# A change to a kernel

A Trainium2 kernel in raw Bass for eight cores. Each change is traced through the code before it is run; then its result is given, and at the end why.

## The inputs

From the reference program:

~~~python
kernel_name = 'mk_seq_postln_d4_jaxref_r8_f7c715'
~~~

The reference program's inputs, by name, type and shape, before any split over the cores:

~~~text
L0_attn_x: float32 [4, 512, 128]
L0_attn_W_in: float32 [128, 512]
L0_attn_b_in: float32 [512]
L0_attn_conv_w: float32 [256, 1, 4]
L0_attn_conv_b: float32 [256]
L0_attn_A: float32 [256, 16]
L0_attn_C: float32 [256, 16]
L0_attn_Dp: float32 [256]
L0_attn_W_out: float32 [256, 128]
L0_attn_b_out: float32 [128]
L0_ffn_router_w: float32 [128, 8]
L0_ffn_router_bias: float32 []
L0_ffn_gate_w: float32 [8, 128, 64]
L0_ffn_up_w: float32 [8, 128, 64]
L0_ffn_down_w: float32 [8, 64, 128]
L0_ffn_s_gate_w: float32 [128, 256]
L0_ffn_s_up_w: float32 [128, 256]
L0_ffn_s_down_w: float32 [256, 128]
L1_attn_w_in: float32 [128, 128]
L1_attn_w_out: float32 [128, 128]
L1_attn_w_gate: float32 [128, 128]
L1_attn_b_gate: float32 [128]
L1_attn_log_decay: float32 [64]
L1_attn_frequency: float32 [64]
L1_attn_coupling: float32 [4, 16, 16]
L1_attn_w_mlp1: float32 [512, 128]
L1_attn_b_mlp1: float32 [512]
L1_attn_w_mlp2: float32 [128, 512]
L1_attn_b_mlp2: float32 [128]
L1_attn_ln1_g: float32 [128]
L1_attn_ln1_b: float32 [128]
L1_attn_ln2_g: float32 [128]
L1_attn_ln2_b: float32 [128]
L1_ffn_W_fc: float32 [512, 128]
L1_ffn_ln_w: float32 [512]
L1_ffn_ln_b: float32 [512]
L1_ffn_W_proj: float32 [128, 512]
L2_attn_wq: float32 [1024, 128]
L2_attn_bq: float32 [1024]
L2_attn_wk: float32 [1024, 128]
L2_attn_bk: float32 [1024]
L2_attn_wv: float32 [1024, 128]
L2_attn_bv: float32 [1024]
L2_attn_wo: float32 [128, 1024]
L2_attn_bo: float32 [128]
L2_ffn_W1: float32 [128, 512]
L2_ffn_b1: float32 [512]
L2_ffn_W2: float32 [512, 128]
L2_ffn_b2: float32 [128]
L3_attn_Wq: float32 [128, 128]
L3_attn_bq: float32 [128]
L3_attn_Wk: float32 [128, 128]
L3_attn_bk: float32 [128]
L3_attn_Wv: float32 [128, 128]
L3_attn_bv: float32 [128]
L3_attn_Wo: float32 [128, 128]
L3_attn_bo: float32 [128]
L3_attn_Wfc: float32 [128, 128]
L3_attn_bfc: float32 [128]
L3_attn_proj: float32 [16, 8]
L3_ffn_Wqkv: float32 [6, 128, 3072]
L3_ffn_q_scale: float32 [6, 64]
L3_ffn_k_scale: float32 [6, 64]
L3_ffn_Wo: float32 [6, 1024, 128]
L3_ffn_ln_g: float32 [6, 128]
L3_ffn_ln_b: float32 [6, 128]
L3_ffn_W1: float32 [6, 128, 682]
L3_ffn_b1: float32 [6, 682]
L3_ffn_W2: float32 [6, 341, 128]
L3_ffn_b2: float32 [6, 128]
~~~

## The kernel

This version passes the check below. Parts that the changes do not touch are left out, as marked.

~~~python
from contextlib import ExitStack, contextmanager
from functools import partial
import numpy as np
import concourse.bass as bass
from concourse import mybir
F32 = mybir.dt.float32
BF16 = mybir.dt.bfloat16
I32 = mybir.dt.int32
ALU = mybir.AluOpType
ACT = mybir.ActivationFunctionType
AX_X = mybir.AxisListType.X
ds = bass.ds
# ... lines 13 to 15 left out
B, L, D = 1, 512, 128
NT = L // P
LN_EPS = 1e-5
BANKS, BANK = 8, 512
FIRST_SEMAPHORES, END_SEMAPHORES = (110, 182), 256
MASKED = -1e30
LARGEST = 3e38
class Signals:
    def __init__(self, nc, ctx, stage, names, first, end):
        self.nums = []
        self.of = {}
        for i, n in enumerate(names.split()):
            assert first + i < end
            s = ctx.enter_context(nc.semaphore(f"{stage}_{n}", num=first + i))
            self.nums.append(s.num)
            self.of[n] = s
    def __getitem__(self, name):
        return self.of[name]
STAGES = ("rec", "moe", "eig", "tern", "att", "mlp", "rf", "lay")
@contextmanager
def stage(nc, name, signals):
    turn = STAGES.index(name) % 2
    first, end = FIRST_SEMAPHORES[turn], (*FIRST_SEMAPHORES, END_SEMAPHORES)[turn + 1]
    with ExitStack() as ctx:
        s = Signals(nc, ctx, name, signals, first, end)
        with nc.Block(no_gpsimd_drain=True) as block:
            yield block, s
        used = range(min(s.nums), max(s.nums) + 1)
        if name == STAGES[-1]:
            nc.all_engine_barrier(sems_to_clear=used)
        else:
            nc.gpsimd.sem_clear(used)
NORM_SIGNALS = " sum_ready stats_ready moments_ready eps_added rstd_ready"
class NormBuffers:
    def __init__(self, sb):
        self.r = sb("norm_sum", [P, NT, D])
        self.stats = sb("norm_stats", [P, NT, 6])
        self.moments = sb("norm_moments", [P, NT, 2])
        self.veps = sb("norm_veps", [P, NT])
        self.rstd = sb("norm_rstd", [P, NT])
WARM_START, WARM_MIX, WARM_CHECK, WARM_EXPERTS, WARM_NORM, WARM_GATE, WARM_LAYERS = 9, 2, 4, 16, 8, 18, 12
WARM_ROOTS, WARM_BARRIER, WARM_TERNARY, WARM_FEATURES, WARM_COPY = (6, 2), 3, 14, 10, 3
SOFT_EXPERTS, SOFT_RELU = 2, 1
ROOTS = ((0, NT - 2), (NT - 2, NT))
def vector_moments(e, s, nb, value, round_=0):
    for t in range(NT):
        e.wait_ge(s["sum_ready"], NT * round_ + t + 1)
        e.bn_stats(nb.stats[:, t], value(t)).then_inc(s["stats_ready"], 1)
    for t in range(NT):
        e.wait_ge(s["stats_ready"], NT * round_ + t + 1)
        e.bn_aggr(nb.moments[:, t], nb.stats[:, t]).then_inc(s["moments_ready"], 1)
def pool_rstd(e, s, nb, half, eps=LN_EPS, round_=0, scale=1.0):
# ... lines 68 to 73 stand in the diff
def vector_normalize(e, s, nb, value, out, round_=0, signal=None):
    for i, (first, end) in enumerate(ROOTS):
        e.wait_ge(s["rstd_ready"], len(ROOTS) * round_ + i + 1)
        for t in range(first, end):
            normed = e.tensor_scalar(out(t), value(t), nb.moments[:, t, 0:1], nb.rstd[:, t:t + 1], ALU.subtract, ALU.mult)
            if signal is not None:
                normed.then_inc(s[signal], 1)
E0 = 256
NS = 16
TAPS = 4
SCAN_STEPS = 8
NEWTON_STEPS = 7
CHECKED = NEWTON_STEPS - 2
NEWTON_TOLERANCE = 4e-6
ROWS = 32
PARTS0 = P // ROWS
STEPS0 = L // PARTS0
EC = E0 // P
def recurrence_stage(nc, ps, x_dram, xT_dram, x_all, W, C, CE, half, nb, next_xT, zeros, eg, ternary, ident_bf, mask_bf):
    with ExitStack() as ctx:
        sbl = lambda n, shape, dtype=F32: ctx.enter_context(nc.sbuf_tensor(n, shape, dtype))
        xT = sbl("r_xT", [P, TAPS - 1 + L])
        mixed = sbl("r_mixed", [P, EC, TAPS, ROWS])
        mix = sbl("r_mix", [P, TAPS * ROWS])
        tap_bias = sbl("r_tap_bias", [P, EC, TAPS])
        bias = sbl("r_bias", [P, EC, TAPS - 1 + STEPS0])
        taps = sbl("r_taps", [P, EC, TAPS])
        skip_bias = sbl("r_skip_bias", [P, EC])
        diagonal = sbl("r_diagonal", [P, EC, TAPS, P])
        down = sbl("r_down", [P, P])
        u_first = sbl("r_u_first", [P, 1])
        xp = sbl("r_xp", [P, EC, TAPS - 1 + L])
# ... lines 106 to 125 left out
        with stage(nc, "rec", names) as (block, s):
# ... lines 127 to 139 left out
            def _(e):
                def project(c):
                    e.matmul(ps[3 + c][:], W["L0_W_in"][:, c * P:(c + 1) * P], xT[:, TAPS - 1:], start=True, stop=True).then_inc(s["xp_psum"], 1)
                def gate(c, i):
                    half = slice(L // 2 * i, L // 2 * (i + 1))
                    mm = e.matmul(ps[6 + c][:, half], W["L0_W_in"][:, E0 + c * P:E0 + (c + 1) * P], xT[:, TAPS - 1:][:, half],
# ... lines 146 to 165 left out
                keep_warm(e, zeros, ps[7], WARM_START)
# ... lines 167 to 172 left out
                keep_warm(e, zeros, ps[7], WARM_MIX)
# ... lines 174 to 209 left out
                keep_warm(e, zeros, ps[6], WARM_CHECK)
# ... lines 211 to 283 left out
            def _(e):
# ... lines 285 to 290 left out
                e.preload_act_table_set("sigmoid_and_others")
                e.wait_ge(s["w_loaded"], 16)
                e.activation(powers.mag[:], W["L1_log_decay"], ACT.Sigmoid).then_inc(s["mag_ready"], 1)
                e.preload_act_table_set("trig_and_small")
# ... lines 295 to 300 left out
                for k in range(NEWTON_STEPS):
# ... lines 302 to 312 left out
                    elif k == CHECKED:
                        e.wait_ge(s["residual_ready"], CHECKED + 1)
                        e.activation(spare[:], residual[:], ACT.Square, scale=1.0 / NEWTON_TOLERANCE, accum_out=norm2[:]).then_inc(s["norm2_ready"], 1)
# ... lines 316 to 339 left out
                e.preload_act_table_set("exp_and_others")
                scalar_copy_next(e, s, next_xT, (ps[1], ps[2]))
            @block.gpsimd
            def _(e):
# ... lines 344 to 370 left out
                pool_rstd(e, s, nb, half)
# ... lines 372 to 386 left out
class PowerBuffers:
    def __init__(self, sb):
        self.phase, self.turns, self.rest, self.half, self.sq, self.sin, self.hold = (
            sb(f"pow_{k}", [P, CH]) for k in ("phase", "turns", "rest", "half", "sq", "sin", "hold"))
# ... lines 391 to 407 left out
def scalar_sines(e, s, b):
    e.wait_ge(s["rest_ready"], 1)
    e.activation(b.sin[:], b.rest[:], ACT.Sin).then_inc(s["sines_ready"], 1)
    e.activation(b.half[:], b.rest[:], ACT.Sin, scale=0.5).then_inc(s["sines_ready"], 1)
    e.preload_act_table_set("sigmoid_and_others")
# ... lines 413 to 417 left out
def vector_power(e, s, W, b, eg, step):
    if step == 0:
        e.wait_ge(s["sines_ready"], 2)
        e.tensor_tensor(b.sq[:], b.half[:], b.half[:], ALU.mult).then_inc(s["power_step"], 1)
# ... lines 422 to 455 left out
def pool_ternary(e, s, W, b):
    then = counted(e, s["ternary_step"])
    for i, name in enumerate(TERNARY):
# ... lines 459 to 484 left out
def scalar_copy_next(e, s, xT, banks, ln=None):
    for i, cols in enumerate((slice(0, (NT - 1) * P), slice((NT - 1) * P, L))):
# ... lines 487 to 489 left out
        else:
            e.activation(xT[:, cols], banks[i][:, cols], ACT.Identity, bias=ln[:, 1:2], scale=ln[:, 0:1])
def vector_finish(e, s, nb, y, x, x_all, relu=False, round_=0, signal=None):
    for step in range(NT + 2):
# ... lines 494 to 504 left out
        if step >= 2:
            t = step - 2
            e.wait_ge(s["stats_ready"], NT * round_ + t + 1)
            e.bn_aggr(nb.moments[:, t], nb.stats[:, t]).then_inc(s["moments_ready"], 1)
# ... lines 509 to 515 left out
def experts_stage(nc, ps, x_all, W, C, half, nb, xT, zeros, ternary, W_later, ident_bf):
    with ExitStack() as ctx:
# ... lines 518 to 542 left out
        with stage(nc, "moe", names) as (block, s):
# ... lines 544 to 600 left out
            def _(e):
                e.wait_ge(s["shifted"], 1)
                e.activation(ex[:], lg[:], ACT.Exp).then_inc(s["exp_ready"], 1)
                e.preload_act_table_set("silu_and_others")
# ... lines 605 to 610 left out
                e.preload_act_table_set("sigmoid_and_others")
                scalar_copy_next(e, s, xT, (ps[0], ps[3]), W["L1_ln1"])
            @block.vector
            def _(e):
# ... lines 615 to 668 left out
                for t in range(NT):
                    e.tensor_scalar(x_all[:, t], nb.r[:, t], nb.moments[:, t, 0:1], own_rstd[:, t:t + 1], ALU.subtract, ALU.mult)
            @block.gpsimd
            def _(e):
                e.tensor_copy(pair_bf[:], C["pair_of_expert"][0:PARTS * NE]).then_inc(s["pair_ready"], 1)
                pool_ternary(e, s, W, ternary)
                pool_rstd(e, s, nb, half, eps=LN_EPS * LN_EPS, scale=1 + LN_EPS)
                e.tensor_scalar(own_eps[:], nb.moments[:, :, 1], LN_EPS, None, ALU.add).then_inc(s["own_eps"], 1)
                e.wait_ge(s["own_eps"], 1)
                e.tensor_tensor(own_rstd[:], own_eps[:], half.to_broadcast([P, NT]), ALU.pow).then_inc(s["own_rstd"], 1)
def eigen_stage(nc, ps, x_all, W, C, half, nb, xT, zeros, eg):
    with ExitStack() as ctx:
# ... lines 681 to 690 left out
        HALF_L, HALF_N, HALF_T = L // 2, NCH // 2, NT // 2
# ... lines 692 to 697 left out
        tiles = lambda i: slice(HALF_T * i, HALF_T * (i + 1))
# ... lines 699 to 702 left out
        with stage(nc, "eig", names) as (block, s):
            @block.tensor
            def _(e):
                for i in range(2):
                    for which, name in enumerate(("L1_w_in", "L1_w_in_swapped")):
# ... lines 708 to 716 left out
                    e.matmul(swapped(i), C["swap"], flat(dd[:, chunks(i)]), start=True, stop=True).then_inc(s["swap2_psum"], 1)
                for i in range(2):
                    for k, part in enumerate((z, z2)):
                        e.wait_ge(s["sin_ready" if k else "cos_ready"], i + 1)
                        for t in range(HALF_T):
                            mm = e.matmul(joined(i)[:, t * P:(t + 1) * P], flat(part[:])[:, HALF_L * i + t * P:HALF_L * i + (t + 1) * P], eg.joined[:],
                                          start=(k == t == 0), stop=(k == 1), skip_group_check=True)
                    mm.then_inc(s["h_psum"], 1)
                keep_warm(e, zeros, ps[0], WARM_GATE)
                tensor_turn(e, lambda t: xn[:, t], ps[0], C["ident"], s["xT_psum"], s["xn_ready"])
                e.wait_ge(s["xT_ready"], 1)
                for c in range(HC):
                    if c >= 2:
                        e.wait_ge(s["mlp_ready"], c - 1)
                    e.matmul(ps[1 + c % 2][:], W["L1_w_mlp1"][:, c * P:(c + 1) * P], xT[:], start=True,
                             stop=True).then_inc(s["mlp_psum"], 1)
                for c, t in contraction_order(HC):
                    if t == 0:
                        e.wait_ge(s["mlp_ready"], c + 1)
                    mm = e.matmul(out[t], hid[:, c, t * P:(t + 1) * P], W["L1_w_mlp2"][:, c * P:(c + 1) * P], start=(c == 0),
                                  stop=(c == HC - 1), skip_group_check=True)
                    if c == HC - 1:
                        mm.then_inc(s["out_psum"], 1)
                tensor_turn_next(e, s, x_all, (ps[0], ps[7]), ps[1], C["ident"], zeros)
            @block.scalar
            def _(e):
                e.wait_ge(s["gate_psum"], 1)
                e.activation(gate[:].rearrange("p t d -> p (t d)"), ps[3][:], ACT.Sigmoid).then_inc(s["gate_ready"], 1)
                e.preload_act_table_set("silu_and_others")
                e.wait_ge(s["xT_psum"], 1)
                ln = W["L1_ln2"]
                e.activation(xT[:], ps[0][:], ACT.Identity, bias=ln[:, 1:2], scale=ln[:, 0:1]).then_inc(s["xT_ready"], 1)
# ... lines 749 to 754 stand in the diff
                e.sem_inc(s["sum_ready"], NT)
                for i in range(2):
                    e.wait_ge(s["beta_psum"], i + 1)
                    e.tensor_tensor(z[:, chunks(i)], chunked(beta(i, 0)), bc(eg.cos[:]), ALU.mult).then_inc(s["turned_in"], 1)
                    e.tensor_tensor(z2[:, chunks(i)], chunked(beta(i, 1)), bc(eg.minus_sin[:]), ALU.mult).then_inc(s["turned_in"], 1)
                    e.wait_ge(s["turned_in"], 2 * (i + 1))
                    e.tensor_tensor(z[:, chunks(i)], z[:, chunks(i)], z2[:, chunks(i)], ALU.add).then_inc(s["z_ready"], 1)
                    e.wait_ge(s["z_ready"], i + 1)
                    e.tensor_tensor_scan(flat(dd[:, chunks(i)])[:, ::-1], flat(eg.decay[:, chunks(i)]), flat(z[:, chunks(i)])[:, ::-1], 0.0,
                                         ALU.mult, ALU.add).then_inc(s["d_ready"], 1)
                for i in range(2):
                    e.wait_ge(s["d_ready"], i + 1)
                    e.tensor_tensor(z[:, chunks(i)], dd[:, chunks(i)], bc(eg.cos[:]), ALU.mult).then_inc(s["c_half"], 1)
                    e.wait_ge(s["c_half"], i + 1)
                    if i == 1:
                        e.tensor_tensor(z[:, HALF_N:HALF_N + 1, 0], chunked(beta(0, 0))[:, HALF_N - 1:, CH - 1], z[:, HALF_N:HALF_N + 1, 0], ALU.add)
                    first = z[:, HALF_N * i + 1:HALF_N * (i + 1), 0]
                    e.tensor_tensor(first, chunked(beta(i, 0))[:, 0:HALF_N - 1, CH - 1], first, ALU.add).then_inc(s["cos_ready"], 1)
                for i in range(2):
                    e.wait_ge(s["swap2_psum"], i + 1)
                    e.tensor_tensor(z2[:, chunks(i)], chunked(swapped(i)), bc(eg.sin[:]), ALU.mult).then_inc(s["sin_ready"], 1)
                e.wait_ge(s["gate_ready"], 1)
                for i in range(2):
                    e.wait_ge(s["h_psum"], i + 1)
                    half_gate = gate[:, tiles(i)].rearrange("p t d -> p (t d)")
                    e.tensor_tensor(half_gate, half_gate, joined(i), ALU.mult).then_inc(s["gated"], 1)
                    e.wait_ge(s["gated"], i + 1)
                    e.tensor_tensor(x1[:, tiles(i)], gate[:, tiles(i)], x_all[:, tiles(i)], ALU.add).then_inc(s["x1_ready"], 1)
                    e.wait_ge(s["x1_ready"], i + 1)
                    for t in range(HALF_T * i, HALF_T * (i + 1)):
                        e.bn_stats(nb.stats[:, t], x1[:, t]).then_inc(s["stats_ready"], 1)
                    for t in range(HALF_T * i, HALF_T * (i + 1)):
                        e.wait_ge(s["stats_ready"], t + 1)
                        e.bn_aggr(nb.moments[:, t], nb.stats[:, t]).then_inc(s["moments_ready"], 1)
# ... lines 789 to 791 left out
                e.tensor_tensor(x1[:], x1[:], xb[:], ALU.add).then_inc(s["x1_ready"], 1)
                e.wait_ge(s["x1_ready"], 3)
                vector_finish(e, s, nb, lambda t: out[t], lambda t: x1[:, t], x_all, round_=1, signal="x_normed")
            @block.gpsimd
            def _(e):
                e.tensor_tensor(xb[:], x_all[:], W["L1_b_mlp2"].unsqueeze(1).to_broadcast([P, NT, D]), ALU.add).then_inc(s["xb_ready"], 1)
                for r in range(2):
                    pool_rstd(e, s, nb, half, round_=r)
def ternary_stage(nc, ps, x_all, W, C, half, nb, xT, zeros):
    HC = HID3 // P
    with ExitStack() as ctx:
        sbl = lambda n, shape: ctx.enter_context(nc.sbuf_tensor(n, shape, F32))
        h = sbl("ter_h", [P, NT, HID3])
        hT = sbl("ter_hT", [P, HC, L])
        names = "h_psum h_normed hT_psum hT_ready" + BATCH_SIGNALS + NEXT_SIGNALS
        with stage(nc, "tern", names) as (block, s):
            @block.tensor
            def _(e):
                for t in range(NT):
                    e.matmul(ps[1 + t][:], xT[:, t * P:(t + 1) * P], W["L1f_W_fc"], start=True,
                             stop=True).then_inc(s["h_psum"], 1)
                keep_warm(e, zeros, ps[0], WARM_TERNARY)
                for c in range(HC):
                    if c >= 2:
                        e.wait_ge(s["hT_ready"], c - 1)
                    tensor_turn(e, lambda t: h[:, t, c * P:(c + 1) * P], ps[5 + c % 2], C["ident"], s["hT_psum"], s["h_normed"])
                for c, t in contraction_order(HC):
                    if t == 0:
                        e.wait_ge(s["hT_ready"], c + 1)
                    mm = e.matmul(ps[1 + t][:, 0:D], hT[:, c, t * P:(t + 1) * P], W["L1f_W_proj"][:, c * P:(c + 1) * P],
                                  start=(c == 0), stop=(c == HC - 1), skip_group_check=True)
                    if c == HC - 1:
                        mm.then_inc(s["out_psum"], 1)
# ... lines 825 to 831 stand in the diff
                for c in range(HC):
                    e.wait_ge(s["hT_psum"], c + 1)
                    e.activation(hT[:, c], ps[5 + c % 2][:], ACT.Identity, bias=W["L1f_ln_b"][:, c:c + 1],
                                 scale=W["L1f_ln_w"][:, c:c + 1]).then_inc(s["hT_ready"], 1)
                scalar_copy_next(e, s, xT, (ps[0], ps[5]))
            @block.vector
            def _(e):
                vector_moments(e, s, nb, lambda t: h[:, t])
                vector_normalize(e, s, nb, lambda t: h[:, t], lambda t: h[:, t], signal="h_normed")
                e.wait_ge(s["h_normed"], NT)
                vector_finish(e, s, nb, lambda t: ps[1 + t][:, 0:D], lambda t: x_all[:, t], x_all, round_=1, signal="x_normed")
            @block.gpsimd
            def _(e):
                pool_rstd(e, s, nb, half)
                pool_rstd(e, s, nb, half, round_=1)
H4, DK4 = 16, 64
PAIRS4 = H4 // 2
SCALE4 = DK4 ** -0.5
QUADS4 = PAIRS4 // 2
STEPS4 = ((0, (0, 1)), (1, (0, 1)), (2, (0,)), (2, (1,)), (3, (0,)), (3, (1,)))
PLACES4 = (0, 4, 8, 10, 12, 14)
PROB_BUFFERS, TURNED_BUFFERS = 8, 8
PER_QUAD = {"S": 6, "M": 6, "R": 6, "T": 12, "E": 12, "D": 12, "C": 12, "V": 4, "O": 2}
ORDER4 = {
    "tensor":
        ("q_even 0", "V-8", "T-19", "S-6", "T-18", "y0 -2", "S-5", "T-17", "k_odd 0", "y3 -2", "T-16", "V-7", "T-15", "y2 -2",
         "k_even 0", "S-4", "v1 0", "T-14", "V-6", "T-13", "S-3", "T-12", "y1 -2", "v0 0", "T-11", "S-2", "T-10", "V-5",
         "q_odd 1", "T-9", "S-1", "T-8",),
    "scalar":
        ("E-19", "C-24", "D-22", "D-20", "rope 0", "E-18", "E-17", "C-22", "D-19", "C-21", "E-16", "D-17", "C-20", "E-15",
         "E-14", "E-13", "C-18", "D-15", "C-17", "E-12", "C-16", "E-11", "C-15", "E-10", "C-14", "E-9", "E-8", "C-13",),
    "vector":
        ("R-6", "D-13", "M-4", "k_even 0", "R-5", "R-4", "k_first 0", "M-3", "C-11", "v1 0", "D-9", "M-2", "R-3", "O-3",
# ... lines 865 to 879 left out
def causal_stage(nc, ps, x_all, W, C, half, nb, xT, zeros, banks, ident_bf, mask_bf, prefetch):
# ... lines 881 to 886 left out
    for engine in ("scalar", "vector", "gpsimd"):
# ... lines 888 to 898 left out
    with ExitStack() as ctx:
# ... lines 900 to 910 left out
        with stage(nc, "att", names) as (block, s):
# ... lines 912 to 954 left out
            def divide(e, u):
                p, i = divmod(u, 2)
                e.wait_ge(s["rsum_ready"], p + 1)
                for n in range(len(step_of(p)[2])):
                    to, part = place(p, i, n), prob[:, u % PROB_BUFFERS, head_cols(p, n)]
                    if e is nc.scalar:
                        done = e.activation(part, part, ACT.Copy, scale=rs[:, to:to + 1])
# ... lines 962 to 991 left out
            def _(e):
# ... lines 993 to 1002 left out
                def scores(p):
# ... lines 1004 to 1012 left out
                    for n, pair in enumerate(pairs):
# ... lines 1014 to 1069 left out
            def _(e):
                def exponentials(u):
# ... lines 1072 to 1075 left out
                    for n in range(len(step_of(p)[2])):
                        to = place(p, i, n)
                        act = e.activation(prob[:, u % PROB_BUFFERS, head_cols(p, n)], S(p, i)[:, head_cols(p, n)], ACT.Exp, bias=nmx[:, to:to + 1],
                                           scale=SCALE4, accum_out=sm[:, to:to + 1])
# ... lines 1080 to 1092 left out
            def _(e):
                def take(item):
# ... lines 1095 to 1101 left out
                    which, odd = HALVES.index(what) // 2, HALVES.index(what) % 2
# ... lines 1103 to 1140 left out
            def _(e):
# ... lines 1142 to 1149 left out
                pool_rstd(e, s, nb, half)
HID5 = 512
def relu_stage(nc, ps, x_all, W, C, half, nb, xT, zeros):
    HC = HID5 // P
    with ExitStack() as ctx:
# ... lines 1155 to 1158 left out
        with stage(nc, "mlp", names) as (block, s):
# ... lines 1160 to 1186 left out
            def _(e):
                e.tensor_tensor(xb[:], x_all[:], W["L2f_b2"].unsqueeze(1).to_broadcast([P, NT, D]), ALU.add).then_inc(s["xb_ready"], 1)
                pool_rstd(e, s, nb, half)
# ... lines 1190 to 1194 left out
def features_stage(nc, ps, x_all, W, C, half, nb, xT, zeros, second, x_win, x_in):
    HF = FEATS // P
    with ExitStack() as ctx:
# ... lines 1198 to 1216 left out
        with stage(nc, "rf", names) as (block, s):
# ... lines 1218 to 1222 left out
            def _(e):
# ... lines 1224 to 1268 left out
                    for m in range(HF):
                        mm = e.matmul(ps[6 + t // 2][:, (t % 2) * WK:(t % 2 + 1) * WK], fT[:, m, t * P:(t + 1) * P], bd[:, m],
                                      start=(m == 0), stop=(m == HF - 1))
                mm.then_inc(s["ratio_psum"], 1)
                for t in range(NT):
                    e.matmul(out[t], C["ones"][0:1, :], W["L3_bfc"][0:1, :], start=True, stop=False, skip_group_check=True)
                keep_warm(e, zeros, ps[1], WARM_COPY)
                e.wait_ge(s["o_ready"], 2)
                tensor_turn(e, lambda t: o[:, t], ps[0], C["ident"], s["oT_psum"])
                keep_warm(e, zeros, ps[6], WARM_COPY)
                e.wait_ge(s["oT_ready"], 1)
                e.matmul(ps[1][:], W["L3_Wo"], oT[:], start=True, stop=True).then_inc(s["h_psum"], 1)
                keep_warm(e, zeros, ps[6], WARM_COPY)
                e.wait_ge(s["hT_ready"], 1)
                for t in range(NT):
                    e.matmul(out[t], hT[:, t * P:(t + 1) * P], W["L3_Wfc"], start=False, stop=True, skip_group_check=True).then_inc(s["out_psum"], 1)
                keep_warm(e, zeros, ps[0], WARM_LAYERS)
            @block.scalar
            def _(e):
                for n, w in enumerate((1, 0)):
                    e.wait_ge(s["t_ready"], n + 1)
                    e.activation(sq[:, w], t_[:, w], ACT.Square).then_inc(s["sq_ready"], 1)
                e.wait_ge(s["v_psum"], 1)
                e.activation(v1[:, :, 0:D], ps[3][:].rearrange("p (t d) -> p t d", d=D), ACT.Copy).then_inc(s["v_ready"], 1)
                for n in range(4):
                    w, j = parts[n]
                    e.wait_ge(s["less_max"], n + 1)
                    x = f[:, w, 2 * j:2 * j + 2]
                    e.activation(x, x, ACT.Exp).then_inc(s["exp_ready"], 1)
                for m in range(HF):
                    e.wait_ge(s["fT_psum"], m + 1)
                    e.activation(fT[:, m], ps[4 + m][:], ACT.Copy).then_inc(s["fT_ready"], 1)
                e.wait_ge(s["oT_psum"], 1)
# ... lines 1302 to 1307 stand in the diff
                for n, (w, name) in enumerate(((1, "k"), (0, "q"))):
                    e.wait_ge(s["proj_psum"], n + 1)
                    e.tensor_scalar(t_[:, w], ps[1 + w][:], W[f"L3_b{name}"], DN6, ALU.add, ALU.mult).then_inc(s["t_ready"], 1)
                def maxima(n, w):
                    for j in range(2):
                        e.wait_ge(s["td_psum"], 2 * n + j + 1)
                        e.tensor_reduce(mx[:, w, 2 * H6 * j:2 * H6 * (j + 1)], heads(td(w, j)[:]), AX_X,
                                        ALU.max).then_inc(s["max_ready"], 1)
                    e.wait_ge(s["diag_psum"], n + 1)
                    e.tensor_scalar(dg[:, w], diag(w)[:, 0:NT * H6], 0.5, None, ALU.mult).then_inc(s["diag_ready"], 1)
                def subtract(n):
                    w, j = parts[n]
                    cols = slice(2 * H6 * j, 2 * H6 * (j + 1))
                    e.wait_ge(s["offset_ready"], 2 - w)
                    e.tensor_tensor(f[:, w, 2 * j:2 * j + 2].rearrange("p t (h m) -> p (t h) m", m=M6), heads(td(w, j)[:]),
                                    less[:, w, cols].unsqueeze(2).to_broadcast(wide), ALU.subtract).then_inc(s["less_max"], 1)
                def finish(n):
                    w, j = parts[n]
                    x = f[:, w, 2 * j:2 * j + 2]
                    e.wait_ge(s["exp_ready"], n + 1)
                    e.tensor_scalar(x, x, EPS6, RATIO6, ALU.add, ALU.mult).then_inc(s["f_ready"], 1)
                maxima(0, 1)
                e.wait_ge(s["max_ready"], 2)
                e.tensor_reduce(kmx[:], mx[:, 1].rearrange("p (t h) -> p h t", h=H6), AX_X, ALU.max).then_inc(s["ktok_ready"], 1)
                e.wait_ge(s["kT_psum"], 1)
                e.tensor_reduce(kall[:], ps[1][0:H6, 0:P], AX_X, ALU.max).then_inc(s["kall_ready"], 1)
                e.wait_ge(s["kall_ready"], 1)
                e.tensor_scalar(kdiag[:], C["ident"][0:H6, 0:H6], kall[:], None, ALU.mult).then_inc(s["kdiag_ready"], 1)
                e.wait_ge(s["diag_ready"], 1)
                e.wait_ge(s["kmax_psum"], 1)
                e.tensor_tensor(less[:, 1].rearrange("p (t h) -> p t h", h=H6), ps[1][:, P:P + H6].unsqueeze(1).to_broadcast([P, NT, H6]),
                                dg[:, 1].rearrange("p (t h) -> p t h", h=H6), ALU.add).then_inc(s["offset_ready"], 1)
                subtract(0)
# ... lines 1341 to 1377 left out
            def _(e):
                pool_rstd(e, s, nb, half)
# ... lines 1380 to 1387 left out
QK_SCALE = 8.0
# ... lines 1389 to 1407 left out
class LayerBuffers:
    def __init__(self, nc, ctx, first_weights):
# ... lines 1410 to 1432 left out
        self.seed = sbl("lay_seed", [P, 2 * H7])
# ... lines 1434 to 1448 left out
        self.moments = sbl("lay_moments", [P, 2])
        self.veps = sbl("lay_veps", [P, 1])
        self.rstd = sbl("lay_rstd", [P, 1])
    def w(self, layer, name):
        return self.weights[layer % WEIGHT_BUFFERS][:, self.at[name]]
ORDER = {
    "tensor":
        ("oT0 -3", "x -1", "oT1 -3", "k0 -1", "k1 -1", "q1 -1", "q0 -1", "out -3", "kT0 -2", "v1 -1", "qT0 -2", "shift -3",
         "kT1 -2", "qT1 -2", "S-4", "S-3", "mlpT -3", "v0 -1", "gate -3", "T-4", "value -3", "T-3", "V-4", "V-3", "mlp -3",),
    "scalar":
        ("v1 -1", "qT0 -2", "kT1 -2", "seed -1", "qT1 -2", "mlpT -3", "E-4", "v0 -1", "E-3", "gate -3", "oT0 -2", "x 0",
         "oT1 -2", "k0 0", "k1 0", "square_k 0", "q0 0", "q1 0", "weights -2", "square_q 0", "kT0 -1",),
    "vector":
        ("normalize_k -2", "normalize_q -2", "turned_k -1", "squares_k -1", "out -3", "squares_q -1", "moments -3",
         "turned_q -1", "normalize -3", "M-4", "M-3", "R-4", "C-4", "R-3", "C-3", "value -3", "D-4", "D-3", "mlp -3",
         "newton -1", "add_q -1",),
    "gpsimd":
        ("straight_q 1", "bias -1", "table 2", "add_k 1", "rstd 0", "straight_k 2",),
}
UNIT_ITEMS = "SMERTCVD"
HALVED = ("q", "k", "v", "qT", "kT", "oT")
WARM_COLUMNS = 256
WARM_FIRST = {"k0": 8, "kT0": 3, "mlpT": 4, "oT0": 1, "q1": 5, "qT0": 3, "qT1": 5, "v0": 16, "v1": 10, "value": 4}
WARM = {"gate": 2, "k0": 2, "value": 6}
WARM_LAST = {"gate": 2, "k0": 2, "kT0": 5, "mlp": 15, "mlpT": 23, "out": 8, "qT0": 6, "shift": 6}
def work_of(engine):
    for n in range(-2, TILES + 3):
        for item in ORDER[engine]:
            if item[0] in UNIT_ITEMS:
                u = NG * n + int(item[1:])
                if 0 <= u < UNITS7:
                    yield item[0], 0, u
            else:
                what, d = item.split()
# ... lines 1483 to 1488 stand in the diff
             "log_ready seed_ready step0_ready step1_ready rnorm_ready normed_k normed_q s_psum max_ready shifted prob_ready sum_ready rsum_ready probT_psum probT_ready "
             "v_psum divided own0 own1 next0 next1 xg_ready xgb_ready stats_ready moments_ready "
             "eps_added rstd_ready table_ready early0 early1 later0 later1 "
             "whole_ready whole_stats whole_moments whole_eps whole_rstd whole_normed stored")
    heads = lambda ap: ap.rearrange("p (h d) -> p h d", d=DK7)
    part_of = {"q": slice(0, INNER7), "k": slice(INNER7, 2 * INNER7)}
    heads_of = {"q": slice(0, H7), "k": slice(H7, 2 * H7)}
    SLOT = {}
# ... lines 1497 to 1503 stand in the diff
    loads_of = lambda layer: (layer + layer % 2) // 2
    OWN, NEXT = 16 * (2 * WINDOWS - 1) * 2, 16 * 2
    with stage(nc, "lay", names) as (block, s):
        S = lambda u, odd: ps[2 + 2 * (u % 2) + odd]
        def both(u, cols):
            return banks[:, 2 + 2 * (u % 2):4 + 2 * (u % 2), cols].rearrange("p o (j k) -> p o j k", j=GP)
        def bank(slot):
            return ps[(0, 1, 7)[SLOT[slot] % 3]]
        def read_signal(slot):
            return s[f"slot{SLOT[slot] % 3}_read"]
        waited = {}
        def is_news(e, name, value):
            news = value > waited.get((e.engine, name), 0)
            if news:
                waited[e.engine, name] = value
            return news
        def wait_free(e, slot):
            if is_news(e, SLOT[slot] % 3, SLOT[slot] // 3):
                e.wait_ge(read_signal(slot), SLOT[slot] // 3)
        def wait_full(e, slot):
            if is_news(e, "full", SLOT[slot] + 1):
                e.wait_ge(s["slot_full"], SLOT[slot] + 1)
        def wait_read(e, slot):
            if is_news(e, SLOT[slot] % 3, SLOT[slot] // 3 + 1):
                e.wait_ge(read_signal(slot), SLOT[slot] // 3 + 1)
        def copy_out(e, out, src):
            return e.activation(out, src, ACT.Copy) if e is nc.scalar else e.tensor_copy(out, src)
        def take_copy(e, slot):
            what, i, n = slot
            src = bank(slot)
            if what == "v":
                if n >= 2:
# ... lines 1536 to 1617 left out
        def _(e):
# ... lines 1619 to 1625 left out
            def fill(slot):
# ... lines 1627 to 1634 left out
                elif what in ("q", "k", "v"):
                    c = 2 * "qkv".index(what) + i
# ... lines 1637 to 1732 left out
            for slot in work_of("tensor"):
# ... lines 1734 to 1739 left out
        def _(e):
            def take(slot):
# ... lines 1742 to 1749 left out
                elif what in ("q", "k"):
                    if n >= RAW_BUFFERS and TAKEN[what, i, n] < TAKEN[what, 1 - i, n]:
# ... lines 1752 to 1757 left out
                elif what == "mlpT":
                    e.activation(lb.xgT[:], src[:, 0:P], ACT.Identity, bias=W(n, "ln")[:, 1:2], scale=W(n, "ln")[:, 0:1]).then_inc(read_signal(slot), 1)
            def gelu(n):
                slot = ("gate", 0, n)
                e.preload_act_table_set("gelu_and_others")
                wait_full(e, slot)
                if n >= 1:
                    wait_full(e, ("mlp", 0, n - 1))
                for c in range(HC7):
                    i = e.activation(lb.hid[:, c], bank(slot)[:, c * P:(c + 1) * P], ACT.Gelu, bias=W(n, "b1")[:, HC7 + c:HC7 + c + 1])
                i.then_inc(read_signal(slot), 1)
                e.preload_act_table_set("natural_log_exp_and_others")
            def exponentials(u):
                e.wait_ge(s["shifted"], u + 1)
                if u >= 2:
                    e.wait_ge(s["probT_psum"], u - 1)
                    e.wait_ge(s["sum_ready"], u - 1)
                e.activation(lb.prob[:, u % 2].rearrange("p j o k -> p (j o k)"), lb.scores[:, u % 2].rearrange("p j o k -> p (j o k)"), ACT.Exp,
                             scale=QK_SCALE).then_inc(s["prob_ready"], 1)
            def seed(n):
                e.wait_ge(s["norm2_ready_k"], n + 1)
                e.wait_ge(s["norm2_ready_q"], n + 1)
                e.activation(lb.ln[:], lb.norm2[:, n % QK_BUFFERS], ACT.Ln).then_inc(s["log_ready"], 1)
                e.wait_ge(s["log_ready"], n + 1)
                if n >= 1:
                    e.wait_ge(s["rnorm_ready"], n)
                e.activation(lb.seed[:], lb.ln[:], ACT.Exp, scale=-0.5).then_inc(s["seed_ready"], 1)
            def load(layer, early):
                cols = slice(0, EARLY_WIDTH) if early else slice(EARLY_WIDTH, LAYER_WIDTH)
                e.dma_start(lb.weights[layer % 2][:, cols], layers_dram[layer][:, cols]).then_inc(s[f"{'early' if early else 'later'}{layer % 2}"], 16)
            def weights(n):
                layer = layer_of(n)
                if layer >= 1 and layer + 1 < DEPTH:
                    wait_read(e, ("mlp", 0, n - WT))
                    load(layer + 1, False)
                if layer + 2 < DEPTH:
                    wait_full(e, max(((what, i, n) for what in "qkv" for i in range(2)), key=SLOT.get))
                    e.wait_ge(s["table_ready"], 4 * (layer + 1))
# ... lines 1796 to 1803 stand in the diff
                elif what == "weights":
                    if at(n) == WT - 1:
                        weights(n)
                elif what == "gate":
                    gelu(n)
                elif what == "seed":
                    seed(n)
                elif what.startswith("square"):
                    square(e, what[-1], n)
                else:
                    take(slot)
        @block.vector
        def _(e):
            def squares(what, n):
                e.wait_ge(s[f"sq_ready_{what}"], n + 1)
                e.tensor_reduce(lb.ss[:, n % QK_BUFFERS, heads_of[what]], heads(lb.sq[:, part_of[what]]), AX_X, ALU.add).then_inc(s[f"squares_ready_{what}"], 1)
                e.wait_ge(s[f"squares_ready_{what}"], n + 1)
                e.tensor_scalar(lb.norm2[:, n % QK_BUFFERS, heads_of[what]], lb.ss[:, n % QK_BUFFERS, heads_of[what]], 1e-24, None,
                                ALU.max).then_inc(s[f"norm2_ready_{what}"], 1)
            def newton(n):
                k = n % QK_BUFFERS
                e.wait_ge(s["seed_ready"], n + 1)
                e.scalar_tensor_tensor(lb.step[:, 0], lb.seed[:], -0.5, lb.norm2[:, k], ALU.mult, ALU.mult).then_inc(s["step0_ready"], 1)
                e.wait_ge(s["step0_ready"], n + 1)
                e.tensor_tensor(lb.step[:, 1], lb.step[:, 0], lb.seed[:], ALU.mult).then_inc(s["step1_ready"], 1)
                e.wait_ge(s["step1_ready"], n + 1)
                e.scalar_tensor_tensor(lb.rn[:, k], lb.step[:, 1], 1.5, lb.seed[:], ALU.add, ALU.mult).then_inc(s["rnorm_ready"], 1)
            def moments(n):
                slot = ("shift", 0, n)
                wait_full(e, slot)
                e.bn_stats(lb.stats[:], bank(slot)[:, 0:D]).then_inc(s["stats_ready"], 1)
                e.wait_ge(s["stats_ready"], n + 1)
                e.bn_aggr(lb.moments[:], lb.stats[:]).then_inc(s["moments_ready"], 1)
            def normalize(n):
                slot = ("shift", 0, n)
                e.wait_ge(s["rstd_ready"], n + 1)
                if n >= 1:
                    wait_full(e, ("mlpT", 0, n - 1))
                e.tensor_scalar(lb.xs[:], bank(slot)[:, 0:D], lb.moments[:, 0:1], lb.rstd[:], ALU.subtract, ALU.mult).then_inc(read_signal(slot), 1)
# ... lines 1843 to 1868 left out
            def whole(t):
# ... lines 1870 to 1873 left out
                e.bn_aggr(nb.moments[:, t], nb.stats[:, t]).then_inc(s["whole_moments"], 1)
            def whole_normalize(t):
                e.wait_ge(s["whole_rstd"], t + 1)
                e.tensor_scalar(x_win[:, t], nb.r[:, t], nb.moments[:, t, 0:1], nb.rstd[:, t:t + 1], ALU.subtract,
# ... lines 1878 to 1895 left out
                if u >= 2:
                    wait_full(e, ("oT", u % NG, (u - 2) // NG))
                e.tensor_tensor(lb.o[:, u % 2].rearrange("p j o d -> p o j d"), both(u, slice(GP * KEYS7, 2 * GP * KEYS7)),
                                lb.rs[:, u % 4].rearrange("p j o -> p o j").unsqueeze(3).to_broadcast([P, 2, GP, DK7]), ALU.mult).then_inc(s["divided"], 1)
            e.memset(lb.zeros[:], 0.0).then_inc(s["zeroed"], 1)
            e.memset(lb.xT[HALF:, 0:1], 0.0).then_inc(s["zeroed"], 1)
            e.memset(lb.kT[:, :, 0:WIN], 0.0).then_inc(s["zeroed"], 1)
            e.tensor_copy(lb.ident[:], C["ident"]).then_inc(s["masks_ready"], 1)
            e.tensor_copy(lb.mask[:].rearrange("p m k -> p (m k)"), late["band_masks"]).then_inc(s["masks_ready"], 1)
            for i in range(2):
                e.memset(lb.blocks[DK7 * i:DK7 * i + WIN, 0, 0], 0.0).then_inc(s["zeroed"], 1)
            own = {"straight": straight, "turned": turned, "add": rotate, "normalize": normalize_heads}
            for slot in work_of("vector"):
                what, i, n = slot
                if what in UNIT_ITEMS:
                    {"M": maxima, "C": partial(copy_turned, e), "R": sums, "D": divide}[what](n)
                elif what[:-2] in own:
                    own[what[:-2]](e, what[-1], n)
                elif what[:-2] == "squares":
                    squares(what[-1], n)
                elif what in ("moments", "normalize", "newton"):
                    {"moments": moments, "normalize": normalize, "newton": newton}[what](n)
                else:
                    take(slot)
            for t in range(WT):
                whole_normalize(t)
        @block.gpsimd
        def _(e):
            def table(layer):
                wait_early(e, layer)
                for i, name in enumerate(("q_scale", "q_scale_rolled", "k_scale", "k_scale_rolled")):
                    plain = late["rope7"][:, i * LW // 2:(i + 1) * LW // 2].rearrange("p (t d) -> p t d", d=DK7)
                    e.tensor_tensor(lb.table[:, layer % 2, i], plain, lb.w(layer, name).unsqueeze(1).to_broadcast([P, WT, DK7]),
# ... lines 1929 to 1937 stand in the diff
                    wait_read(e, ("mlp", 0, n - 2))
                e.tensor_tensor(lb.xgb[:, n % 2], lb.xg[:, n % 2], W(n, "b2"), ALU.add).then_inc(s["xgb_ready"], 1)
            for what, i, n in work_of("gpsimd"):
                if what == "table":
                    if at(n) == 0:
                        table(layer_of(n))
                elif what in ("rstd", "bias"):
                    {"rstd": rstd, "bias": bias}[what](n)
                else:
                    {"add": partial(rotate, e), "turned": partial(turned, e), "straight": partial(straight, e), "square": partial(square, e),
                     "normalize": partial(normalize_heads, e)}[what[:-2]](what[-1], n)
            for t in range(WT):
                e.wait_ge(s["whole_moments"], t + 1)
                e.tensor_scalar(nb.veps[:, t:t + 1], nb.moments[:, t, 1:2], LN_EPS, None, ALU.add).then_inc(s["whole_eps"], 1)
                e.wait_ge(s["whole_eps"], t + 1)
                e.tensor_tensor(nb.rstd[:, t:t + 1], nb.veps[:, t:t + 1], half, ALU.pow).then_inc(s["whole_rstd"], 1)
class Packed:
    def __init__(self, nc, ctx, name, layout, dram, first=()):
        self.width = sum(w for _, w in layout)
        self.all = ctx.enter_context(nc.sbuf_tensor(name + "_sb", [P, self.width], F32))
        self.dram = dram
        self.at = {}
        self.ends = []
        o = 0
        for n, w in layout:
            self.at[n] = (o, w)
            o += w
            if n in first:
                self.ends.append(o)
    def __getitem__(self, name):
        o, w = self.at[name]
        return self.all[:, o:o + w]
class Names:
# ... lines 1971 to 1974 left out
def build(nc, a, layouts):
    with ExitStack() as ctx:
# ... lines 1977 to 1982 left out
        nb = NormBuffers(sb)
        half = C["minus_half"]
# ... lines 1985 to 1989 left out
        with ExitStack() as early:
# ... lines 1991 to 1996 left out
            with ExitStack() as first:
# ... lines 1998 to 2000 left out
                recurrence_stage(nc, ps, a["L0_attn_x"], a["L0_attn_xT"], x_all, W, C, CE, half, nb, xT, zeros, eg, ternary, ident_bf, mask_bf)
                args = (nc, ps, x_all, W, CC, half, nb, xT, zeros)
# ... lines 2003 to 2005 left out
            args = (nc, ps, x_all, W_later, CC, half, nb, xT, zeros)
# ... lines 2007 to 2010 left out
        layers_stage(nc, ps, banks, x_win, x_in, C, late, half, LayerBuffers(nc, ctx, first_weights), a["layers"], nb, a["out"])
def host_layouts(v, window):
# ... lines 2013 to 2023 left out
    add = lambda n, w: weights.append((n, np.ascontiguousarray(w, dtype=np.float32)))
# ... lines 2025 to 2073 left out
    for w in "qk":
        wt, bt = np.asarray(v[f"L2_attn_w{w}"]), np.asarray(v[f"L2_attn_b{w}"])
        for odd, name in enumerate(("even", "odd")):
# ... lines 2077 to 2118 left out
    for odd, name in enumerate(("even", "odd")):
# ... lines 2120 to 2192 left out
~~~

## The check

Each version is built for the chip and then run in the instruction-level simulator with its race detector on. The run must end, and the outputs must be finite and agree with the reference within bounds. A version can fail by a data race, a semaphore race, a deadlock, NaN or inf, wrong values, a read of memory that it has not written, or a refusal by the build. The simulator fills memory that was never written with NaN and refuses most reads of bytes that still belong to an earlier tile.

## Change 1, to the kernel above

~~~diff
--- before.py
+++ after.py
@@ -68,6 +68,9 @@
     for i, (first, end) in enumerate(ROOTS):
         tiles, n = slice(first, end), len(ROOTS) * round_ + i + 1
         e.wait_ge(s["moments_ready"], NT * round_ + end)
+        if scale == 1.0:
+            e.tensor_scalar(nb.rstd[:, tiles], nb.moments[:, tiles, 1], eps, -0.5, ALU.add, ALU.pow).then_inc(s["rstd_ready"], 1)
+            continue
         e.tensor_scalar(nb.veps[:, tiles], nb.moments[:, tiles, 1], scale, eps, ALU.mult, ALU.add).then_inc(s["eps_added"], 1)
         e.wait_ge(s["eps_added"], n)
         e.tensor_tensor(nb.rstd[:, tiles], nb.veps[:, tiles], half.to_broadcast([P, end - first]), ALU.pow).then_inc(s["rstd_ready"], 1)
@@ -749,6 +752,7 @@
                 for c in range(HC):
                     e.wait_ge(s["mlp_psum"], c + 1)
                     e.activation(hid[:, c], ps[1 + c % 2][:], ACT.Silu, bias=W["L1_b_mlp1"][:, c:c + 1]).then_inc(s["mlp_ready"], 1)
+                e.preload_act_table_set("gelu_and_others")
                 scalar_copy_next(e, s, xT, (ps[0], ps[7]))
             @block.vector
             def _(e):
@@ -825,7 +829,6 @@
                 tensor_turn_next(e, s, x_all, (ps[0], ps[5]), ps[7], C["ident"], zeros)
             @block.scalar
             def _(e):
-                e.preload_act_table_set("gelu_and_others")
                 for t in range(NT):
                     e.wait_ge(s["h_psum"], t + 1)
                     e.activation(h[:, t], ps[1 + t][:], ACT.Gelu).then_inc(s["sum_ready"], 1)
@@ -1302,6 +1305,7 @@
                 e.activation(oT[:], ps[0][:], ACT.Copy).then_inc(s["oT_ready"], 1)
                 e.wait_ge(s["h_psum"], 1)
                 e.activation(hT[:], ps[1][:], ACT.Identity, bias=W["L3_bo"]).then_inc(s["hT_ready"], 1)
+                e.preload_act_table_set("natural_log_exp_and_others")
             @block.vector
             def _(e):
                 e.memset(v1[:, :, D:], 1.0).then_inc(s["one_ready"], 1)
@@ -1483,6 +1487,11 @@
                 if 0 <= n + int(d) < TILES:
                     half = what[-1] if what[-1] in "01" else ""
                     yield what.removesuffix(half), int(half or 0), n + int(d)
+def scalar_work():
+    work = [*work_of("scalar")]
+    work.remove(("seed", 0, 0))
+    work.insert(work.index(("x", 0, 1)) + 1, ("seed", 0, 0))
+    return work
 def layers_stage(nc, ps, banks, x_win, x_in, C, late, half, lb, layers_dram, nb, out):
     names = ("zeroed masks_ready slot_full slot0_read slot1_read slot2_read first_half_turned sq_ready_k sq_ready_q squares_ready_k squares_ready_q "
              "straight_ready_k straight_ready_q turned_ready_k turned_ready_q rotated_k rotated_q norm2_ready_k norm2_ready_q "
@@ -1497,7 +1506,7 @@
     for slot in work_of("tensor"):
         if slot[0] not in UNIT_ITEMS:
             SLOT[slot] = len(SLOT)
-    TAKEN = {slot: k for k, slot in enumerate(work_of("scalar"))}
+    TAKEN = {slot: k for k, slot in enumerate(scalar_work())}
     layer_of = lambda n: n // WT
     at = lambda n: n % WT
     W = lambda n, name: lb.w(layer_of(n), name)
@@ -1796,8 +1805,7 @@
                     load(layer + 2, True)
             load(1, True)
             load(1, False)
-            e.preload_act_table_set("natural_log_exp_and_others")
-            for slot in work_of("scalar"):
+            for slot in scalar_work():
                 what, i, n = slot
                 if what in UNIT_ITEMS:
                     {"E": exponentials, "C": partial(copy_turned, e)}[what](n)
@@ -1929,9 +1937,7 @@
                                     ALU.mult).then_inc(s["table_ready"], 1)
             def rstd(n):
                 e.wait_ge(s["moments_ready"], n + 1)
-                e.tensor_scalar(lb.veps[:], lb.moments[:, 1:2], LN_EPS, None, ALU.add).then_inc(s["eps_added"], 1)
-                e.wait_ge(s["eps_added"], n + 1)
-                e.tensor_tensor(lb.rstd[:], lb.veps[:], half, ALU.pow).then_inc(s["rstd_ready"], 1)
+                e.tensor_scalar(lb.rstd[:], lb.moments[:, 1:2], LN_EPS, -0.5, ALU.add, ALU.pow).then_inc(s["rstd_ready"], 1)
             def bias(n):
                 e.wait_ge(s["xg_ready"], n + 1)
                 if n >= 2:
~~~

### Trace

1. Hunks in order.
 - `pool_rstd`: when `scale == 1.0`, one GpSimd `tensor_scalar` writes `nb.rstd[:, tiles]` from `nb.moments[:, tiles, 1]`, increments `rstd_ready` and skips `nb.veps` and `eps_added`.
 - Eigen scalar: `preload_act_table_set("gelu_and_others")` is added before `scalar_copy_next`.
 - Ternary scalar: the same preload is removed from the start.
 - Features scalar: a preload of `natural_log_exp_and_others` is added at the end.
 - `scalar_work` moves `("seed", 0, 0)` to just after `("x", 0, 1)`. `TAKEN` and the scalar loop use it, and the preload before that loop goes.
 - Layers `rstd(n)`: the same fusion into `lb.rstd`.

2. Is the fused arithmetic the same? The old path computes `moments * 1.0 + eps`, then `veps ** half` with `half = C["minus_half"]`. The new path computes `(moments + eps) ** -0.5`. With `ALU.add, ALU.pow` the first scalar pairs with add and the second with pow, so the order is right. Shapes: for `ROOTS[0]` = (0, NT-2) = (0, 2), both sides are [128, 2]; for (2, 4) the same. In the layers both are [128, 1]. All operands are fp32 in SBUF, so the ban on GpSimd reaching PSUM is not met.

3. Is `pow` legal as the second op of a GpSimd `tensor_scalar` with immediates? The kernel already issues two-op immediate `tensor_scalar` on GpSimd (`scale, eps, ALU.mult, ALU.add`) and `ALU.pow` on GpSimd through `tensor_tensor`. The new form combines the two. The Trainium skill does not say whether that pairing is refused. No printed line forbids it; a small build risk remains.

4. Do skipped `eps_added` counts starve a wait? The waits on it stand in `pool_rstd` after the `continue`. The printed call with another scale is in moe: `scale=1 + LN_EPS`, round 0. There `scale == 1.0` is false, so i=0 increments to 1 and waits 1, then i=1 increments to 2 and waits 2. Stages have separate `Signals`, and all scale-1 stages skip both increment and wait. In eigen, rounds 0 and 1 both take the new branch, so no half-counted round arises. Lines 372 to 386 and 1380 to 1387 are left out, so a wait there is not visible. In layers, both printed uses inside `rstd(n)` go together; `whole_eps` is separate. Counts agree.

5. Does `rstd_ready` still mean the same? Per round it rises twice, to 1 and 2, then 3 and 4. `vector_normalize` waits `len(ROOTS) * round_ + i + 1`. Closed by `.then_inc(s["rstd_ready"], 1)` on the writing instruction itself.

6. Write-after-read on `nb.rstd`, round 1 in ternary: the write waits `moments_ready >= 4 + end`. The round-0 readers run on vector, which then waits `h_normed >= NT`, where those readers increment `h_normed`. The `bn_aggr` that raises `moments_ready` comes later on vector. The old write of `rstd` hung on this same wait; `eps_added` came from GpSimd itself and told nothing about vector. In eigen the round-1 moments come after `out_psum`, which follows the turn of the normalized tiles. Part of that normalize is left out (789 to 791), but this edge was never carried by the removed wait.

7. Same question for `lb.rstd`. Vector's order is `moments -3`, `turned_q -1`, `normalize -3`: moments(0), normalize(0), moments(1). `rstd(1)` waits `moments_ready >= 2`, raised by moments(1), which is behind normalize(0) on the strict FIFO vector queue. In addition, `normalize` increments `read_signal(slot)` and its bank and output pass through tensor before later work. The old write had the same `moments_ready` source, and removing `eps_added` takes away only a GpSimd self-wait that ordered the now absent `lb.veps`. Reading `lb.moments` and writing `lb.rstd` now finish in one instruction, so `rstd_ready` also covers the moments read.

8. Which table is active at `ACT.Gelu` in ternary? Eigen's last Silu is issued before the new preload, then `scalar_copy_next(e, s, xT, (ps[0], ps[7]))` with `ln=None`. Its printed else branch is Identity; the None branch is left out (487 to 489). The Trainium skill's ScalarE page says cheap functions such as copy and identity are in every set, and the queue is strict FIFO, so Silu is not overtaken. Ternary's first activation is then Gelu under `gelu_and_others`. The table carries across a stage, as moe's closing sigmoid preload serves eigen's `ACT.Sigmoid`.

9. Layers: after the features preload the scalar stream holds only two `load` DMAs (four-part `load(1, True)`, `load(1, False)`) and then copies until the squares and `seed`. `gelu` switches to gelu and back to `natural_log_exp_and_others`. Between them, `Ln` and `Exp` meet their set. Nothing follows the preload in features' scalar block.

10. Scalar order with the move. Turn n=1 yields `v1` 0, seed 0, then `v0` 0 and `x` 1 (unit items have u = NG*1-4 and -3; if NG is 2 these are negative and are dropped; NG itself is not printed), then `k0` 1. New: v1 0, v0 0, x 1, seed 0, k0 1. `("x", 0, 1)` exists, since `"x 0"` yields it at n=1, so `index` succeeds; `remove` finds the seed.

11. Can `x` 1 wait for something that needs seed 0? Tensor slots: x0=0, k0=1, k1=2, q1=3, q0=4, v1=5, v0=6, x1=7. x1 uses place 7%3=1 and needs `slot1_read >= 2`: the reads of k0 and q0 of tile 0, taken by scalar at n=0. v1 (5) needs one read of place 2 (k1); v0 (6) needs two of place 0 (x0 and q1). All stand before seed in the scalar stream. Tensor items ahead of x1 at n=1 with tile -1 or less drop out. The fill bodies are partly left out, but no printed fill wait names `seed_ready` or `rnorm_ready`.

12. Does seed 0 then get its inputs? It waits `norm2_ready_k` and `_q` >= 1, from vector's squares of tile 0, which wait `sq_ready_*` >= 1 from scalar turn 0. Vector blocks on `seed_ready >= 1` only in newton(0), after both squares and after `turned_q` 0. GpSimd's `add_k` and `straight` bodies are mostly left out, but none ahead of x 1 on tensor depends on newton by the printed slots. So no cycle appears: seed, then newton, then rn.

13. Did `v0` 0 or `x` 1 lean on seed's waits for ordering? x 1 writes its own tile's columns of `xT`, not those of tile 0; the last tile-0 reader, v0 0, is in any case ahead of x1's fill on tensor, TensorE matmuls complete in order, and x 1 has the full wait. v0 0 writes a first use. Seed uses no `is_news`, so the build-time `waited` map is unchanged by its move. `TAKEN` compares only q and k slots of one tile, and their relative order is kept. Later, seed(1) rewrites `lb.seed` after `rnorm_ready >= 1`, unchanged; `square_k` 1 still follows seed 0.

14. Weighing: no fault is found. The riskiest new access is the one-instruction write of `nb.rstd` and `lb.rstd`, closed by `e.wait_ge(s["moments_ready"], ...)` in front and `then_inc(s["rstd_ready"], 1)` on it. What remains is a possible refusal of the pow pairing (H) and a hidden wait in unseen lines (D). The forecast is a pass.

Verdict before the run: it passes the check (chance of passing: 87 in 100).

### Result

The version was refused by the build.

~~~text
AssertionError: tensor_scalar on nc.gpsimd: op0=add and op1=pow must each be one of bypass, add, subtract, mult, max, min, is_equal, is_gt, is_ge, is_le, is_lt, the Pool engine's TENSOR_SCALAR op set (neuron-cc: NCC_IXCG966 "Instruction engine check failed (Pool)"; a bit-vector op pair is a Vector-engine-only form there, NCC_IBIR766). not_equal and the bit-vector ops run on nc.vector.tensor_scalar; divide, pow, mod and abs_max on neither engine's tensor_scalar
  line 2007, in build: recurrence_stage(nc, ps, a["L0_attn_x"], a["L0_attn_xT"], x_all, W, C, CE, half, nb, xT, zeros, eg, ternary, ident_bf, mask_bf)
  line 345, in recurrence_stage: @block.gpsimd
  line 374, in _: pool_rstd(e, s, nb, half)
  line 72, in pool_rstd: e.tensor_scalar(nb.rstd[:, tiles], nb.moments[:, tiles, 1], eps, -0.5, ALU.add, ALU.pow).then_inc(s["rstd_ready"], 1)
~~~

## Trying a fix

The build refuses a `tensor_scalar` on `nc.gpsimd` with op0=add and op1=pow, at line 72 in `pool_rstd`, reached from `recurrence_stage`. The default `scale=1.0` takes the change's new branch, whose line pairs `ALU.add` with `ALU.pow`. Step 3 named this pairing as a risk but let it stand. The message puts pow on neither engine's `tensor_scalar`, so swapping operands or engines does not help. The root needs the `tensor_tensor` form with `half`, which the kernel already builds on GpSimd, fed by a sum that is awaited through `eps_added`. Removing the branch restores that pair and its counts for each `ROOTS` part. The change makes the same slip in the layers' `rstd(n)`, which needs the same mend. The moved table preloads and `scalar_work` stay.

~~~diff
--- before.py
+++ after.py
@@ -69,7 +69,4 @@
         tiles, n = slice(first, end), len(ROOTS) * round_ + i + 1
         e.wait_ge(s["moments_ready"], NT * round_ + end)
-        if scale == 1.0:
-            e.tensor_scalar(nb.rstd[:, tiles], nb.moments[:, tiles, 1], eps, -0.5, ALU.add, ALU.pow).then_inc(s["rstd_ready"], 1)
-            continue
         e.tensor_scalar(nb.veps[:, tiles], nb.moments[:, tiles, 1], scale, eps, ALU.mult, ALU.add).then_inc(s["eps_added"], 1)
         e.wait_ge(s["eps_added"], n)
@@ -1938,5 +1935,7 @@
             def rstd(n):
                 e.wait_ge(s["moments_ready"], n + 1)
-                e.tensor_scalar(lb.rstd[:], lb.moments[:, 1:2], LN_EPS, -0.5, ALU.add, ALU.pow).then_inc(s["rstd_ready"], 1)
+                e.tensor_scalar(lb.veps[:], lb.moments[:, 1:2], LN_EPS, None, ALU.add).then_inc(s["eps_added"], 1)
+                e.wait_ge(s["eps_added"], n + 1)
+                e.tensor_tensor(lb.rstd[:], lb.veps[:], half, ALU.pow).then_inc(s["rstd_ready"], 1)
             def bias(n):
                 e.wait_ge(s["xg_ready"], n + 1)
~~~

Both forms of the root are again those of the passing kernel, with their buffers and counts, so no refused pow is left. The refusal may have hidden a fault in the moved preloads or in the later `seed` of tile 0. The printed table order and slot order show none: `x` of tile 1 needs nothing from that seed. Left-out fills and waits carry the remaining risk, and a pass is the likelier result. Chance of passing: 90 in 100.

The patched version passed the check.

The pass confirms that `tensor_tensor` with `half` builds where the refused form did not, and that the moved preloads and `scalar_work` hold together with it; the patched version was not run on a chip. The patch cures the fault and gives up the fusion in `pool_rstd` and the layers' `rstd(n)`. No run tested the second place alone. The printed `whole_rstd` and `own_rstd` lines already use `tensor_tensor`, so they need no mend.

## Why change 1 failed

An op set belongs to an instruction form on a given engine, not to the engine as a whole: the build's own message sets it out for the Pool `TENSOR_SCALAR`. Before the change only the scaling and the sum went through that form and the power went through `tensor_tensor`, which protected these lines. The assertion fires while the program is traced, so no semaphore count or buffer is involved. The layers' `rstd(n)` was not reached in the failing build.

On a chip. The build refuses this version, so no program exists and nothing reaches a chip.

The trace in hindsight. Step 3 went wrong. It asked the right question and then closed it by combining two separate facts: that a two-op immediate `tensor_scalar` with `ALU.mult, ALU.add` builds on GpSimd, and that `ALU.pow` builds there through `tensor_tensor`. Neither shows that `tensor_scalar` accepts `pow`. "No printed line forbids it" rested the step on the absence of a rule. It kept "a small build risk", and step 14 listed the possible refusal beside a hidden wait but still forecast a pass.

The printed kernel gave a hint. `pool_rstd` and the layers' `rstd` both spend an extra instruction, a wait and a constant, `half = C["minus_half"]`, to raise to a power that a `tensor_scalar` immediate would carry directly. Such a detour suggests that the short form is refused, though it does not prove it.

Steps 2 and 4 to 7 concern the fused instructions, which no run executed, so neither result tests them. Steps 8 to 13 concern tables and order. In step 9 the word "four-part" is a slip, since the printed `load` issues one `dma_start` per call; nothing turned on it. The patched version keeps the moved preloads and `scalar_work`, so its pass agrees with the conclusions of steps 8 to 13.

To carry over. When a change folds a GpSimd `tensor_tensor` op into a `tensor_scalar`, check that op against the Pool `TENSOR_SCALAR` set; an op accepted in one instruction form on an engine is not thereby accepted in another, and the message rules `pow` out of `tensor_scalar` on both engines.
